# A change to a kernel

A Trainium2 kernel in Tile for eight cores. Each change is traced through the code before it is run; then its result is given, and at the end why.

## The inputs

From the reference program:

~~~python
kernel_name = 'mk_conv_attn_hybrid_d2_conv_nhwc128_r4_942bb1'
~~~

The reference program's inputs, by name, type and shape, before any split over the cores:

~~~text
x: bfloat16 [16, 56, 56, 32]
L0_conv_norm1_g: bfloat16 [32]
L0_conv_norm1_b: bfloat16 [32]
L0_conv_qkv_w: bfloat16 [96, 32]
L0_conv_qkv_b: bfloat16 [96]
L0_conv_out_w: bfloat16 [32, 32]
L0_conv_out_b: bfloat16 [32]
L0_conv_pe_table: bfloat16 [4, 169]
L0_conv_norm2_g: bfloat16 [32]
L0_conv_norm2_b: bfloat16 [32]
L0_conv_mlp_w1: bfloat16 [128, 32]
L0_conv_mlp_b1: bfloat16 [128]
L0_conv_mlp_w2: bfloat16 [32, 128]
L0_conv_mlp_b2: bfloat16 [32]
L1_attn_Wq: bfloat16 [32, 32]
L1_attn_bq: bfloat16 [32]
L1_attn_Wk: bfloat16 [32, 32]
L1_attn_bk: bfloat16 [32]
L1_attn_Wv: bfloat16 [32, 32]
L1_attn_bv: bfloat16 [32]
L1_ffn_gate_w: bfloat16 [16, 32]
L1_ffn_gate_b: bfloat16 [16]
L1_ffn_weight1: bfloat16 [16, 33, 128]
L1_ffn_weight2: bfloat16 [16, 129, 32]
~~~

## The kernel

This version passes the check below.

~~~python
import numpy as np
import ml_dtypes
import concourse.bass as bass
from concourse import mybir
F = mybir.dt.float32
BF = mybir.dt.bfloat16
A = mybir.ActivationFunctionType
O = mybir.AluOpType
X = mybir.AxisListType.X
PSUM = bass.MemoryType.PSUM
NCORES = 8
GRP = [list(range(NCORES))]
def input_shard_spec():
    return {"x": (("core_a", "core_b", "hbm"), None, None, None)}
def _consts():
    cb = {}
    I32 = np.eye(32)
    C = I32 - 1.0 / 32
    cb["ident"] = np.eye(128)
    cb["cblk"] = np.kron(np.eye(4), C)
    cb["vblk"] = np.kron(np.eye(4), np.full((32, 32), 1.0 / 32))
    jr = np.zeros((128, 128))
    for k in range(49):
        jr[k, 48 - k] = 1
        jr[k, 64 + 48 - k] = 1
    jr[64:113] = jr[0:49]
    cb["jrev"] = jr
    om = np.zeros((128, 4, 64))
    for ab in range(2):
        for h in range(4):
            om[ab * 64 : ab * 64 + 49, h, ab * 32 + h * 8 : ab * 32 + h * 8 + 8] = 1
    cb["onesm"] = om.reshape(128, 256)
    bd = np.zeros((128, 4, 32))
    for j in range(4):
        bd[32 * j : 32 * j + 32, j] = 1
    cb["bdmask"] = bd.reshape(128, 128)
    D = np.zeros((128, 32))
    D[:32] = I32
    D[31, :] = -1
    D[:32, 31] = 0
    cb["dmat"] = D
    onec = np.zeros((128, 1))
    onec[31::32] = 1
    cb["onecol"] = np.repeat(onec, 2, axis=1)
    sb = np.zeros((128, 2, 128))
    sb[8, 0] = 1
    sb[10, 1] = 1
    cb["selb"] = sb.reshape(128, 256)
    bd64 = np.zeros((128, 4, 32))
    for j in range(4):
        bd64[16 * j : 16 * j + 16, j] = 1
    cb["bd64"] = bd64.reshape(128, 128)
    cf = {}
    cf["ident"] = np.eye(128)
    cf["avg4"] = np.kron(np.ones((4, 4)) / 4, I32)
    mh = np.zeros((128, 4))
    for p in range(128):
        mh[p, (p % 32) // 8] = 1
    cf["maskh"] = mh
    mj = np.zeros((128, 4))
    for p in range(128):
        mj[p, p // 32] = 1
    cf["maskj"] = mj
    lm = np.zeros((128, 128))
    lm[16:64, :] = -1e30
    lm[0:16, 64:128] = -1e30
    cf["lmask"] = lm
    se = np.zeros((128, 64))
    se[:64] = np.kron(np.ones((4, 4)), np.eye(16))
    cf["sele"] = se
    j8 = np.zeros((128, 4, 8))
    for j in range(4):
        j8[16 * j : 16 * j + 16, j] = 1
    cf["jm8"] = j8.reshape(128, 32)
    return cb, cf
def _pack(d):
    off, o, arrs = {}, 0, []
    for k, v in d.items():
        off[k] = (o, v.shape[1])
        o += v.shape[1]
        arrs.append(v)
    return np.concatenate(arrs, axis=1), off
class K:
    pass
def load_consts(tc, ins, pool, k, _):
    nc = tc.nc
    cb, cf = _consts()
    cbv, cbo = _pack(cb)
    cfv, cfo = _pack(cf)
    cbd = nc.inline_tensor(np.ascontiguousarray(cbv).astype(ml_dtypes.bfloat16), name="cpack_b")
    cfd = nc.inline_tensor(np.ascontiguousarray(cfv).astype(np.float32), name="cpack_f")
    cbt = pool.tile([128, cbv.shape[1]], BF, name="cbt")
    cft = pool.tile([128, cfv.shape[1]], F, name="cft")
    nc.scalar.dma_start(out=cbt[:], in_=cbd[:, :])
    k.xr0 = load_x(tc, ins, pool, 0)
    nc.scalar.dma_start(out=cft[:], in_=cfd[:, :])
    k.b = {n: cbt[:, o : o + w] for n, (o, w) in cbo.items()}
    k.f = {n: cft[:, o : o + w] for n, (o, w) in cfo.items()}
    vr = pool.tile([11, 32], BF, name="vr")
    vr128 = pool.tile([12, 128], BF, name="vr128")
    P = "L0_conv_"
    def row(eng, dst, name, n=32):
        eng.dma_start(out=dst, in_=ins[name][:].rearrange("(a b) -> a b", b=n))
    def load(shape, src, name, eng=nc.scalar):
        t = pool.tile(shape, BF, name=name)
        eng.dma_start(out=t[:], in_=src)
        return t
    row(nc.sync, vr[0:1, :], P + "norm1_g")
    row(nc.sync, vr[1:2, :], P + "norm1_b")
    row(nc.sync, vr[2:5, :], P + "qkv_b")
    row(nc.sync, vr[6:7, :], P + "norm2_g")
    row(nc.sync, vr[5:6, :], P + "out_b")
    row(nc.gpsimd, vr[7:8, :], P + "norm2_b")
    row(nc.gpsimd, vr128[11:12, :], P + "mlp_b1", 128)
    row(nc.gpsimd, vr[8:9, :], P + "mlp_b2")
    row(nc.gpsimd, vr[9:10, :], "L1_attn_bq")
    row(nc.gpsimd, vr[10:11, :], "L1_attn_bv")
    qkvw = load([96, 32], ins[P + "qkv_w"][:, :], "qkvw")
    wo = load([32, 32], ins[P + "out_w"][:, :], "wo")
    w1 = load([128, 32], ins[P + "mlp_w1"][:, :], "w1")
    w2 = load([32, 128], ins[P + "mlp_w2"][:, :], "w2", nc.sync)
    tb = pool.tile([113, 4, 91], BF, name="tb")
    tab = ins[P + "pe_table"]
    for a in range(7):
        src = bass.AP(tab.tensor if hasattr(tab, "tensor") else tab, a, [[13, 7], [169, 4], [1, 85]])
        for o, eng in ((0, nc.sync), (64, nc.scalar)):
            eng.dma_start(out=tb[o + a * 7 : o + a * 7 + 7, :, 0:85], in_=src)
    def later():
        k.raw["aq"] = load([32, 32], ins["L1_attn_Wq"][:, :], "aq", nc.sync)
        k.raw["ak"] = load([32, 32], ins["L1_attn_Wk"][:, :], "ak", nc.sync)
        k.raw["av"] = load([32, 32], ins["L1_attn_Wv"][:, :], "av", nc.sync)
        k.raw["gw"] = load([16, 32], ins["L1_ffn_gate_w"][:, :], "gw", nc.sync)
        k.w1e = load([33, 16, 128], ins["L1_ffn_weight1"][:, :, :].rearrange("e d h -> d e h"), "w1e", nc.sync)
        k.w2e = load([128, 16, 32], ins["L1_ffn_weight2"][:, 0:128, :].rearrange("e h o -> h e o"), "w2e", nc.sync)
        b2e = pool.tile([64, 32], BF, name="b2e")
        for j in range(4):
            nc.sync.dma_start(out=b2e[16 * j : 16 * j + 16, :], in_=ins["L1_ffn_weight2"][:, 128, :])
        k.b2e = b2e
    k.later = later
    k.eps5 = pool.tile([128, 1], F, name="eps5")
    nc.vector.memset(k.eps5[:], 1e-5)
    k.mhalf = pool.tile([128, 16], F, name="mhalf")
    nc.vector.memset(k.mhalf[:], -0.5)
    k.raw = dict(vr=vr, vr128=vr128, qkvw=qkvw, wo=wo, w1=w1, w2=w2, tb=tb)
    return k
def setup(tc, ins, k, pool, ps):
    nc = tc.nc
    vr, vr128, qkvw, wo, w1, w2, tb = (k.raw[n] for n in ("vr", "vr128", "qkvw", "wo", "w1", "w2", "tb"))
    V = nc.vector
    T = nc.tensor
    idb = k.b["ident"]
    bdm = k.b["bdmask"].rearrange("p (j c) -> p j c", j=4)
    def rep4(t, rows, n):
        r = pool.tile([rows, 4, n], BF, name=f"rep{rep4.i}")
        rep4.i += 1
        V.tensor_copy(r[:], t.unsqueeze(1).to_broadcast([rows, 4, n]))
        return r
    rep4.i = 0
    V.tensor_copy(vr128[0:11, :].rearrange("p (j c) -> p j c", j=4), vr[:, :].unsqueeze(1).to_broadcast([11, 4, 32]))
    pt = ps.tile([128, 1024], BF, name="wps", tag="b")
    T.transpose(pt[:, 0:12], vr128[:, :], idb[0:12, 0:12])
    vc = pool.tile([128, 12], F, name="vc")
    vcb = pool.tile([128, 12], BF, name="vcb")
    V.tensor_copy(vc[:], pt[:, 0:12])
    V.tensor_copy(vcb[:], pt[:, 0:12])
    k.vc = vc
    qw4 = rep4(qkvw[:], 96, 32)
    yield
    pt = ps.tile([128, 1024], BF, name="wps", tag="b")
    T.transpose(pt[:, 0:96], qw4[:].rearrange("p j c -> p (j c)"), idb[0:96, 0:96])
    wraw = pool.tile([128, 96], BF, name="wraw")
    wg = pool.tile([128, 96], BF, name="wg")
    V.tensor_copy(wraw[:], pt[:, 0:96])
    V.tensor_scalar(wg[:], pt[:, 0:96], vc[:, 0:1], None, op0=O.mult)
    sq8 = float(1.0 / np.sqrt(8.0))
    def blockdiag(src, name, scale=1.0, dt=BF):
        t = pool.tile([128, 4, 32], dt, name=name)
        V.scalar_tensor_tensor(t[:], src.unsqueeze(1).to_broadcast([128, 4, 32]), scale, bdm, op0=O.mult, op1=O.mult)
        return t[:].rearrange("p j c -> p (j c)")
    k.bdq = blockdiag(wg[:, 0:32], "bdq", sq8)
    k.bdk = blockdiag(wg[:, 32:64], "bdk")
    k.bdv = blockdiag(wg[:, 64:96], "bdv")
    def bc4(ap, n):
        r = rep4(ap, 32, n)
        return r[:].rearrange("p j c -> p (j c)")
    yield
    pf = ps.tile([128, 512], F, name="wpf", tag="b")
    T.matmul(pf[:, 0:1], bc4(wraw[0:32, 0:32], 32), vcb[0:32, 1:2], start=True, stop=True)
    k.biasq = pool.tile([128, 1], F, name="biasq")
    V.tensor_scalar(k.biasq[:], pf[:, 0:1], vc[:, 2:3], sq8, op0=O.add, op1=O.mult)
    yield
    pf = ps.tile([128, 512], F, name="wpf", tag="b")
    T.matmul(pf[0:32, 0:1], wraw[0:32, 64:96], vcb[0:32, 1:2], start=True, stop=True)
    bvt = pool.tile([32, 1], BF, name="bvt")
    V.tensor_scalar(bvt[:], pf[0:32, 0:1], vc[0:32, 4:5], None, op0=O.add)
    yield
    pf = ps.tile([128, 512], F, name="wpf", tag="b")
    T.matmul(pf[:, 0:32], bc4(wo[:, :], 32), k.b["cblk"][0:32, 0:32], start=True, stop=True)
    k.bdo = blockdiag(pf[:, 0:32], "bdo")
    cwo = pool.tile([32, 32], BF, name="cwo")
    V.tensor_copy(cwo[:], pf[0:32, 0:32])
    yield
    pf = ps.tile([128, 512], F, name="wpf", tag="b")
    T.matmul(pf[:, 0:1], bc4(cwo[:, :], 32), bvt[:, :], start=True, stop=False)
    T.matmul(pf[:, 0:1], bc4(k.b["cblk"][0:32, 0:32], 32), vcb[0:32, 5:6], start=False, stop=True)
    k.biaso = pool.tile([128, 1], F, name="biaso")
    V.tensor_copy(k.biaso[:], pf[:, 0:1])
    k.bt = pool.tile([113, 4, 7, 7], BF, name="bt")
    for o in (0, 64):
        V.tensor_copy(k.bt[o : o + 49], tb[o : o + 49].rearrange("p h (r t) -> p h t r", t=13)[:, :, 0:7, :])
    w14 = rep4(w1[:], 128, 32)
    yield
    pt = ps.tile([128, 1024], BF, name="wps", tag="b")
    T.transpose(pt[:, 0:128], w14[:].rearrange("p j c -> p (j c)"), idb)
    w1r = pool.tile([32, 128], BF, name="w1r")
    k.w1g = pool.tile([128, 128], BF, name="w1g")
    V.tensor_copy(w1r[:], pt[0:32, 0:128])
    V.tensor_scalar(k.w1g[:], pt[:, 0:128], vc[:, 6:7], None, op0=O.mult)
    yield
    pf = ps.tile([128, 512], F, name="wpf", tag="b")
    T.matmul(pf[:, 0:1], w1r[:], vcb[0:32, 7:8], start=True, stop=True)
    k.biasm = pool.tile([128, 1], F, name="biasm")
    V.tensor_scalar(k.biasm[:], pf[:, 0:1], vc[:, 11:12], None, op0=O.add)
    yield
    pt = ps.tile([128, 1024], BF, name="wps", tag="b")
    T.transpose(pt[:, 0:32], w2[:], idb[0:32, 0:32])
    aq, ak, av, gw = (k.raw[n] for n in ("aq", "ak", "av", "gw"))
    T.transpose(pt[0:32, 128:160], aq[:], idb[0:32, 0:32])
    T.transpose(pt[0:32, 256:288], ak[:], idb[0:32, 0:32])
    k.w2t = pool.tile([128, 32], BF, name="w2t")
    V.tensor_copy(k.w2t[:], pt[:, 0:32])
    aqt = pool.tile([32, 32], BF, name="aqt")
    akt = pool.tile([32, 32], BF, name="akt")
    V.tensor_copy(aqt[:], pt[0:32, 128:160])
    V.tensor_copy(akt[:], pt[0:32, 256:288])
    s32 = float(1.0 / np.sqrt(32.0))
    yield
    pf = ps.tile([128, 512], F, name="wpf", tag="b")
    akt4 = bc4(akt[:, :], 32)
    T.matmul(pf[:, 0:128], bc4(aqt[:, :], 32), akt4, start=True, stop=True)
    k.a4m = pool.tile([128, 4, 128], BF, name="a4m")
    for j in range(4):
        V.tensor_scalar(k.a4m[:, j, :], pf[:, 0:128], k.f["maskj"][:, j : j + 1], s32, op0=O.mult, op1=O.mult)
    yield
    pf = ps.tile([128, 512], F, name="wpf", tag="b")
    T.matmul(pf[:, 0:1], akt4, vcb[0:32, 9:10], start=True, stop=True)
    k.u = pool.tile([128, 1], F, name="ucol")
    V.tensor_scalar(k.u[:], pf[:, 0:1], s32, None, op0=O.mult)
    yield
    pf = ps.tile([128, 512], F, name="wpf", tag="b")
    T.matmul(pf[:, 0:32], bc4(k.b["dmat"][0:32, :], 32), av[:, :], start=True, stop=True)
    k.w33 = pool.tile([128, 33], BF, name="w33")
    V.tensor_copy(k.w33[:, 0:32], pf[:, 0:32])
    V.tensor_copy(k.w33[:, 32:33], k.b["onecol"][:, 0:1])
    yield
    pf = ps.tile([128, 512], F, name="wpf", tag="b")
    selb = k.b["selb"].rearrange("p (s m) -> p s m", s=2)
    T.matmul(pf[:, 0:32], selb[0:11, 0, :], vr[:, :], start=True, stop=True)
    T.matmul(pf[:, 64:96], selb[0:11, 1, :], vr[:, :], start=True, stop=True)
    k.b2bc = pool.tile([128, 32], F, name="b2bc")
    k.bvbc = pool.tile([128, 32], F, name="bvbc")
    V.tensor_copy(k.b2bc[:], pf[:, 0:32])
    V.tensor_copy(k.bvbc[:], pf[:, 64:96])
    gw4 = rep4(gw[:], 16, 32)
    yield
    pt = ps.tile([128, 1024], BF, name="wps", tag="b")
    T.transpose(pt[:, 0:16], gw4[:].rearrange("p j c -> p (j c)"), idb[0:16, 0:16])
    k.bdg = pool.tile([128, 4, 16], F, name="bdg")
    V.tensor_tensor(k.bdg[:], pt[:, 0:16].unsqueeze(1).to_broadcast([128, 4, 16]), bdm[:, :, 0:16], op=O.mult)
def load_x(tc, ins, pool, img):
    nc = tc.nc
    x = ins["x"]
    xr = pool.tile([112, 28, 32], BF, name=f"xr{img}")
    n = 0
    for c in range(2):
        for half in range(2):
            p0 = c * 56 + half * 28
            cols = [(0, 28, 25)] if half else [(3, 28, 0), (0, 3, 53)]
            rows = [(0, 28, 25)] if c else [(3, 28, 0), (0, 3, 53)]
            for r0, r1, sr in rows:
                for n0, n1, scol in cols:
                    n += 1
                    eng = nc.scalar if img == 0 and n % 2 else nc.sync
                    eng.dma_start(
                        out=xr[p0 + r0 : p0 + r1, n0:n1, :],
                        in_=x[img, sr : sr + r1 - r0, scol : scol + n1 - n0, :],
                    )
    return xr
def load_xu(tc, ins, pool, img):
    nc = tc.nc
    x = ins["x"]
    xu = pool.tile([128, 25, 32], BF, name=f"xu{img}")
    flat = x[img, :, :, :].rearrange("r w c -> (r w) c")
    nc.gpsimd.memset(xu[:, 24, :], 0.0)
    for c in range(2):
        nc.sync.dma_start(out=xu[:, 12 * c : 12 * c + 12, :], in_=flat[1536 * c : 1536 * c + 1536, :].rearrange("(p n) c -> p n c", n=12))
    nc.sync.dma_start(out=xu[0:64, 24, :], in_=flat[3072:3136, :])
    return xu
def together(*gens):
    gens = list(gens)
    while gens:
        for g in list(gens):
            if next(g, gens) is gens:
                gens.remove(g)
        yield
class Stage0:
    def __init__(self, tc, k, st, w, ps, img, vm, xr, xu):
        self.__dict__.update(tc=tc, k=k, st=st, w=w, ps=ps, img=img, vm=vm, xr=xr, xu=xu)
        self.act = img == 0
    def bank(self, name, tag=None, dt=F, n=512):
        return self.ps.tile([128, n], dt, name=name, tag=tag or self.k.tag)
    def copy(self, out, in_):
        nc = self.tc.nc
        nc.scalar.copy(out, in_) if self.act else nc.vector.tensor_copy(out, in_)
    def gn(self):
        nc, k, w = self.tc.nc, self.k, self.w0
        V, S, T, G = nc.vector, nc.scalar, nc.tensor, nc.gpsimd
        idb = k.b["ident"]
        xp = w.tile([112, 7, 4, 32], BF, name="xp", bufs=2)
        V.tensor_copy(xp[:], self.xr[:].rearrange("p (j t) c -> p t j c", j=4))
        yield
        xt_ps = self.bank("xt_ps", dt=BF, n=1024)
        for t in range(7):
            T.transpose(xt_ps[:, 112 * t : 112 * t + 112], xp[:, t, :, :].rearrange("p j c -> p (j c)"), idb[0:112, 0:112])
        stats = w.tile([128, 2, 6], F, name="stats", bufs=2)
        for s in range(2):
            V.bn_stats(stats[:, s, :], xt_ps[:, s * 392 : s * 392 + 392])
        self.xt = w.tile([128, 16, 7, 7], BF, name="xt", bufs=2)
        xv = xt_ps[:, 0:784].rearrange("p (t w r) -> p t w r", t=7, r=7)
        for c in range(2):
            self.copy(self.xt[:, 8 * c : 8 * c + 8].rearrange("p w t r -> p t w r"), xv[:, :, 8 * c : 8 * c + 8, :])
        mv = w.tile([128, 2], F, name="mv", bufs=2)
        V.bn_aggr(mv[:], stats[:])
        me = w.tile([128, 2], F, name="me", bufs=2)
        V.tensor_copy(me[:, 0:1], mv[:, 0:1])
        V.scalar_tensor_tensor(me[:, 1:2], mv[:, 0:1], mv[:, 0:1], mv[:, 1:2], op0=O.mult, op1=O.add)
        yield
        g_ps = self.bank("g_ps")
        T.matmul(g_ps[:, 0:2], k.f["avg4"], me[:], start=True, stop=True)
        gm = w.tile([128, 4], F, name="gm", bufs=2)
        V.tensor_copy(gm[:, 0:2], g_ps[:, 0:2])
        V.tensor_tensor(gm[:, 2:3], gm[:, 0:1], gm[:, 0:1], op=O.mult)
        V.tensor_tensor(gm[:, 3:4], gm[:, 1:2], gm[:, 2:3], op=O.subtract)
        gr = w.tile([128, 2], F, name="gr", bufs=2)
        S.activation(gr[:, 0:1], gm[:, 3:4], A.Ln, bias=k.eps5[:])
        S.activation(gr[:, 1:2], gr[:, 0:1], A.Exp, scale=-0.5)
        self.sc = w.tile([128, 128], BF, name="sc", bufs=2)
        V.tensor_scalar(self.sc[:], k.b["cblk"], gr[:, 1:2], None, op0=O.mult)
        nb = w.tile([128, 1], BF, name="nb", bufs=2)
        V.scalar_tensor_tensor(nb[:], gm[:, 0:1], -1.0, gr[:, 1:2], op0=O.mult, op1=O.mult)
        yield
        cb_ps = self.bank("cb_ps")
        T.matmul(cb_ps[:, 0:1], k.b["cblk"], nb[:], start=True, stop=True)
        self.cbias = w.tile([128, 1], F, name="cbias", bufs=2)
        V.tensor_copy(self.cbias[:], cb_ps[:, 0:1])
    def layernorm(self, zc, bias, out):
        nc, k, w = self.tc.nc, self.k, self.w0
        V, S, T, G = nc.vector, nc.scalar, nc.tensor, nc.gpsimd
        zs = w.tile([128, 392], BF, name="zs", bufs=4)
        sq = w.tile([128, 392], BF, name="sq", bufs=4)
        ln = w.tile([128, 392], F, name="ln", bufs=4)
        rs = w.tile([128, 392], BF, name="rs", bufs=4)
        if self.act:
            S.activation(sq[:], zc[:, 0:392], A.Square, bias=bias)
            V.tensor_scalar(zs[:], zc[:, 0:392], bias, None, op0=O.add)
        else:
            V.tensor_scalar(zs[:], zc[:, 0:392], bias, None, op0=O.add)
            V.tensor_tensor(sq[:], zs[:], zs[:], op=O.mult)
        yield
        vps = self.bank("var_ps")
        T.matmul(vps[:, 0:392], k.b["vblk"], sq[:], start=True, stop=True)
        S.activation(ln[:], vps[:, 0:392], A.Ln, bias=k.eps5[:])
        S.activation(rs[:], ln[:], A.Exp, scale=-0.5)
        V.tensor_tensor(out, zs[:], rs[:], op=O.mult)
    def window(self, c):
        nc, k, w, ps = self.tc.nc, self.k, self.w0, self.ps
        V, S, T, G = nc.vector, nc.scalar, nc.tensor, nc.gpsimd
        zc = self.bank("zc")
        T.matmul(zc[:, 0:392], self.sc[:], self.xt[:].rearrange("p w t r -> p (w t r)")[:, 392 * c : 392 * c + 392], start=True, stop=True)
        hn = w.tile([128, 408], BF, name="hn", bufs=4)
        G.memset(hn[:, 392:408], 0.0)
        yield from self.layernorm(zc, self.cbias[:], hn[:, 0:392])
        yield
        q_ps, k_ps = self.bank("q_ps"), self.bank("k_ps")
        T.matmul(q_ps[:, 0:392], k.bdq, hn[:, 0:392], start=True, stop=True)
        T.matmul(k_ps[:, 0:392], k.bdk, hn[:, 0:392], start=True, stop=True)
        qt = w.tile([128, 392], BF, name="qt", bufs=4)
        if self.act:
            S.activation(qt[:], q_ps[:, 0:392], A.Identity, bias=k.biasq[:])
        else:
            V.tensor_scalar(qt[:], q_ps[:, 0:392], k.biasq[:], None, op0=O.add)
        kt = w.tile([128, 408], BF, name="kt", bufs=4)
        G.memset(kt[:, 392:408], 0.0)
        V.tensor_copy(kt[:, 0:392], k_ps[:, 0:392])
        qbd = w.tile([128, 4, 392], BF, name="qbd", bufs=4)
        for h in range(4):
            V.tensor_scalar(qbd[:, h, :], qt[:], k.f["maskh"][:, h : h + 1], None, op0=O.mult)
        v_ps = self.bank("v_ps")
        for wi in range(8):
            ab, wp = wi % 2, wi // 2
            T.matmul(v_ps[64 * ab : 64 * ab + 64, wp * 128 : wp * 128 + 128], hn[:, wi * 49 : wi * 49 + 64], k.bdv, start=True, stop=True)
        vm = self.vm
        for ab in range(2):
            full = vm[64 * ab : 64 * ab + 49, :]
            dst = bass.AP(full.tensor, full.offset + c * 16 * 256 + ab * 32, [list(full.ap[0]), [256, 16], [72, 4], [1, 8]])
            src = v_ps[64 * ab : 64 * ab + 49, :].rearrange("p (w h d) -> p w h d", h=4, d=8)
            if ab:
                self.copy(dst, src)
            else:
                V.tensor_copy(dst, src)
        yield
        vmv = vm[:].rearrange("p (w h x) -> p w h x", h=4, x=64)
        onesm = k.b["onesm"].rearrange("p (h m) -> p h m", h=4)
        on = w.tile([128, 392], BF, name="on", bufs=4)
        def scores(i2):
            sp = [self.bank(f"sc{j}") for j in range(4)]
            for j in range(4):
                o = 64 * (j % 2)
                bt2 = k.bt[o : o + 49].rearrange("p h t r -> p (h t r)").unsqueeze(1).to_broadcast([49, 2, 196])
                T.matmul(sp[j][:, 0:392], k.b["jrev"][o : o + 49, :], bt2, start=True, stop=False, tile_position=(o, 0), skip_group_check=True)
            for hf in range(2):
                for j in range(4):
                    for ab in range(2):
                        wi = 4 * hf + 2 * i2 + ab
                        T.matmul(
                            sp[j][64 * ab : 64 * ab + 64, hf * 196 : hf * 196 + 196],
                            kt[32 * j : 32 * j + 32, wi * 49 : wi * 49 + 64],
                            qbd[32 * j : 32 * j + 32, :, wi * 49 : wi * 49 + 49],
                            start=False, stop=True, tile_position=(32 * j, 64 * ab), skip_group_check=True,
                        )
            p = w.tile([128, 4, 2, 4, 7, 7], BF, name="pw", bufs=3)
            for j in range(4):
                S.activation(p[:, j].rearrange("p f h t r -> p (f h t r)"), sp[j][:, 0:392], A.Exp)
            return p
        def pv(i2, p):
            oz = self.bank("oz", tag="oz")
            ov = oz[:, 0:196].rearrange("p (r j t) -> p j t r", r=7, j=4)
            zv = oz[:, 196:392].rearrange("p (r j t) -> p j t r", r=7, j=4)
            for j in range(4):
                for h in range(4):
                    for hf in range(2):
                        wp = c * 4 + hf * 2 + i2
                        T.matmul(ov[64 * hf : 64 * hf + 64, j, :, :], vmv[:, wp * 4 + j, h, :], p[:, j, hf, h, :, :],
                                 start=(h == 0), stop=(h == 3), tile_position=(0, 64 * hf), skip_group_check=True)
            for jp in range(2):
                for h in range(4):
                    for hf in range(2):
                        T.matmul(zv[64 * hf : 64 * hf + 64, 2 * jp : 2 * jp + 2, :, :], onesm[:, h, :], p[:, 2 * jp : 2 * jp + 2, hf, h, :, :],
                                 start=(h == 0), stop=(h == 3), tile_position=(0, 64 * hf), skip_group_check=True)
            lz = w.tile([128, 196], F, name="lz", bufs=4)
            rz = w.tile([128, 196], F, name="rz", bufs=4)
            S.activation(lz[:], oz[:, 196:392], A.Ln)
            S.activation(rz[:], lz[:], A.Exp, scale=-1.0)
            V.tensor_tensor(on[:, 196 * i2 : 196 * i2 + 196], oz[:, 0:196], rz[:], op=O.mult)
        p0 = scores(0)
        yield
        p1 = scores(1)
        yield
        pv(0, p0)
        yield
        pv(1, p1)
        yield
        oc = self.bank("oc")
        T.matmul(oc[:, 0:392], k.bdo, on[:], start=True, stop=True)
        h2 = w.tile([128, 392], BF, name="h2", bufs=4)
        yield from self.layernorm(oc, k.biaso[:], h2[:])
        yield
        if not hasattr(self, "gp"):
            self.gp = self.w.tile([128, 3136], BF, name="gp", bufs=2)
        gv = self.gp[:].rearrange("p (i ab r hf c) -> p i ab r hf c", i=4, ab=2, r=7, hf=2)
        for R in range(4):
            hf, ab = R // 2, R % 2
            m_ps = self.bank("m_ps")
            T.matmul(m_ps[:, 0:392], k.w1g[32 * R : 32 * R + 32, :], h2[32 * R : 32 * R + 32, :], start=True, stop=True, tile_position=(32 * R, 0))
            dst = gv[:, 2 * c : 2 * c + 2, ab, :, hf, :]
            src = m_ps[:, 0:392].rearrange("p (i r c) -> p i r c", i=2, r=7)
            if self.act and R % 2:
                S.activation(dst, src, A.Identity, bias=k.biasm[:])
            else:
                V.tensor_scalar(dst, src, k.biasm[:], None, op0=O.add)
            if R % 2:
                yield
    def gelu(self):
        nc, k, w = self.tc.nc, self.k, self.w
        S = nc.scalar
        self.g = w.tile([128, 3200], BF, name="g", bufs=2)
        nc.gpsimd.memset(self.g[:, 3136:3200], 0.0)
        if self.act:
            for c in range(2):
                ins = S.activation(self.g[:, 1568 * c : 1568 * c + 1568], self.gp[:, 1568 * c : 1568 * c + 1568], A.Gelu)
        else:
            ins = S.activation(self.g[:, 0:3136], self.gp[:], A.Gelu)
        with self.tc.issue_after(ins.ins):
            S.preload_act_table_set("natural_log_exp_and_others")
        st, img = self.st, self.img
        self.x1b = st.tile([128, 28, 32], BF, name=f"x1b{img}")
        nc.gpsimd.memset(self.x1b[:, 25:28, :], 0.0)
        self.x1v = st.tile([128, 25, 32], BF, name=f"x1v{img}")
        nc.gpsimd.memset(self.x1v[:, :, 31:32], 1.0)
        self.vh = st.tile([128, 32], BF, name=f"vh{img}")
        self.res = st.tile([128, 25, 32], F, name=f"res{img}")
        self.x1t = [st.tile([128, 3 + c, 128], BF, name=f"x1t{img}_{c}") for c in range(2)]
        self.gt = [st.tile([128, 4 if q < 6 else 1, 128], BF, name=f"gt{img}_{q}") for q in range(7)]
        self.xb = w.tile([128, 25, 32], F, name="xb", bufs=2)
        nc.gpsimd.tensor_tensor(self.xb[:], self.xu[:], k.b2bc[:].unsqueeze(1).to_broadcast([128, 25, 32]), op=O.add)
    def tokens(self, c):
        nc, k, w = self.tc.nc, self.k, self.w
        V, S, T, G = nc.vector, nc.scalar, nc.tensor, nc.gpsimd
        nn = 12 + c
        sl = slice(12 * c, 12 * c + nn)
        g = self.g
        y_ps = self.bank("y_ps")
        for i in range(nn):
            f0 = 1536 * c + i
            ga = g[:, f0 : f0 + 12 * 127 + 1 : 12] if i < 12 else g[:, 3072:3200]
            T.matmul(y_ps[:, i * 32 : i * 32 + 32], ga, k.w2t[:], start=True, stop=True)
        t = w.tile([128, 13, 32], F, name="t", bufs=2)[:, 0:nn, :]
        V.tensor_tensor(t, y_ps[:, 0 : nn * 32].rearrange("p (n c) -> p n c", c=32), self.xb[:, sl, :], op=O.add)
        yield
        sm = w.tile([128, 13], F, name="sm", bufs=2)[:, 0:nn]
        V.tensor_reduce(sm, t, axis=X, op=O.add)
        V.tensor_scalar(sm, sm, 1.0 / 32, None, op0=O.mult)
        tcn = w.tile([128, 13, 32], F, name="tcn", bufs=2)[:, 0:nn, :]
        V.tensor_tensor(tcn, t, sm.unsqueeze(2).to_broadcast([128, nn, 32]), op=O.subtract)
        sq = w.tile([128, 13, 32], F, name="tsq", bufs=2)[:, 0:nn, :]
        if self.act:
            S.activation(sq, tcn, A.Square)
        else:
            G.tensor_tensor(sq, tcn, tcn, op=O.mult)
        vv = w.tile([128, 13], F, name="vv", bufs=2)[:, 0:nn]
        V.tensor_reduce(vv, sq, axis=X, op=O.add)
        rt = w.tile([128, 13], F, name="rt", bufs=2)[:, 0:nn]
        if self.act:
            lt = w.tile([128, 13], F, name="lt", bufs=2)[:, 0:nn]
            S.activation(lt, vv, A.Ln, scale=1.0 / 32, bias=k.eps5[:])
            S.activation(rt, lt, A.Exp, scale=-0.5)
        else:
            V.tensor_scalar(vv, vv, 1.0 / 32, 1e-5, op0=O.mult, op1=O.add)
            G.tensor_tensor(rt, vv, k.mhalf[:, 0:nn], op=O.pow)
        rb = rt.unsqueeze(2).to_broadcast([128, nn, 32])
        V.tensor_tensor(self.x1b[:, sl, :], tcn, rb, op=O.mult)
        yield
        x1t = self.x1t[c]
        tp = self.bank("tp", dt=BF, n=1024)
        nq = 3 + c
        for i in range(nq):
            q = 3 * c + i
            T.transpose(tp[:, 128 * i : 128 * i + 128], self.x1b[:, 4 * q : 4 * q + 4, :].rearrange("p n c -> p (n c)"), k.b["ident"])
        self.copy(x1t[:], tp[:, 0 : 128 * nq].rearrange("p (q m) -> p q m", m=128))
        for i in range(nq):
            q = 3 * c + i
            n4 = 4 if q < 6 else 1
            gps = self.bank("gps")
            for jj in range(n4):
                T.matmul(gps[:, 128 * jj : 128 * jj + 128], k.a4m[:, jj, :], x1t[:, i, :], start=True, stop=True)
            yield
            V.tensor_scalar(self.gt[q][:], gps[:, 0 : 128 * n4].rearrange("p (n m) -> p n m", m=128), k.u[:], None, op0=O.add)
        G.tensor_copy(self.x1v[:, sl, 0:31], self.x1b[:, sl, 0:31])
        if c:
            V.tensor_copy(self.vh[0:64, :], self.x1v[0:64, 24, :])
            V.tensor_copy(self.vh[64:128, :], self.x1v[0:64, 24, :])
        x1 = w.tile([128, 13, 32], F, name="x1", bufs=1)[:, 0:nn, :]
        G.tensor_tensor(x1, tcn, rb, op=O.mult)
        G.tensor_tensor(x1, x1, k.bvbc[:].unsqueeze(1).to_broadcast([128, nn, 32]), op=O.add)
        G.tensor_tensor(self.res[:, sl, :], t, x1, op=O.add)
    def windows(self):
        yield from self.gn()
        yield from together(self.window(0), self.window(1))
    def after(self):
        self.gelu()
        yield
        yield from together(self.tokens(0), self.tokens(1))
    def ktile(self, n):
        jj, q = n % 4, n // 4
        return self.x1t[0 if q < 3 else 1][32 * jj : 32 * jj + 32, q if q < 3 else q - 3, :]
    def gcols(self, B, jj):
        return self.gt[B][32 * jj : 32 * jj + 32, :, :].rearrange("p n q -> p (n q)")
class Attn:
    def __init__(self, tc, k, st, w, ps, s0):
        self.__dict__.update(tc=tc, k=k, st=st, w=w, ps=ps, s0=s0, img=s0.img)
        img = self.img
        nc = tc.nc
        self.t2 = st.tile([128, 28, 32], F, name=f"t2_{img}")
        nc.gpsimd.memset(self.t2[:, 24:28, :], 0.0)
        self.x2b = w.tile([128, 28, 32], BF, name="x2b", bufs=2)
        self.L = w.tile([64, 896], F, name="L", bufs=2)
        self.cand = w.tile([64, 56], F, name="cand", bufs=2)
    def units(self):
        us = []
        for B in range(6):
            us += [(B, [[(n, 0, 512)] for n in range(3 * i, 3 * i + 3)]) for i in range(8)]
            if B % 2 == 0:
                us.insert(len(us) - 2, (B, None))
        bks = [[(4 * q + jj, 64 * q, 64) for q in range(6)] for jj in range(4)]
        us += [(6, bks[0:3]), (6, None), (6, bks[3:4])]
        return us
    def scores(self, B, bks):
        nc, k, w, ps, s0 = self.tc.nc, self.k, self.w, self.ps, self.s0
        S, T = nc.scalar, nc.tensor
        s = k.slots(ps)
        if bks is None:
            k24 = s0.x1t[1][0:32, 3, 0:64]
            ph = w.tile([128, 512], BF, name="ph", bufs=2)
            self.ph[B] = ph
            if B < 6:
                self.ph[B + 1] = ph
                for hb in range(2):
                    T.matmul(s[64 * hb : 64 * hb + 64, 0, :], k24, s0.gcols(B + hb, 0), start=True, stop=True,
                             tile_position=(0, 64 * hb), skip_group_check=True)
                S.activation(ph[:], s[:, 0, :], A.Exp)
            else:
                T.matmul(s[0:64, 0, 0:64], k24, s0.gcols(6, 0)[:, 0:64], start=True, stop=True, tile_position=(0, 0))
                S.activation(ph[0:64, 0:64], s[0:64, 0, 0:64], A.Exp)
            return None
        p = w.tile([128, 3, 512], BF, name="p", bufs=5)
        for b, bk in enumerate(bks):
            for n, c0, cn in bk:
                T.matmul(s[:, b, c0 : c0 + cn], s0.ktile(n), s0.gcols(B, n % 4)[:, 0:cn], start=True, stop=True, tile_position=(32 * (n % 4), 0))
        nb, cc = len(bks), bks[0][-1][1] + bks[0][-1][2]
        S.activation(p[:, 0:nb, 0:cc], s[:, 0:nb, 0:cc], A.Exp)
        return p
    def pv(self, B, bks, p, last):
        T = self.tc.nc.tensor
        s0 = self.s0
        nq = 512 if B < 6 else 64
        if B not in self.acc:
            self.acc[B] = self.ps.tile([128, 512], F, name="acc", tag="acc")
        acc = self.acc[B]
        for b, bk in enumerate(bks):
            for n, c0, cn in bk:
                cg = n % 4
                T.matmul(acc[32 * cg : 32 * cg + 32, 0:nq], s0.x1v[:, n, :], p[:, b, c0 : c0 + cn], start=(n < 4), stop=(n >= 21),
                         tile_position=(0, 32 * cg), skip_group_check=True)
        if last:
            hb = B % 2
            T.matmul(acc[0:32, 0:nq], s0.vh[64 * hb : 64 * hb + 64, :], self.ph[B][64 * hb : 64 * hb + 64, 0:nq], start=False, stop=True,
                     tile_position=(64 * hb, 0), skip_group_check=True)
    def stream(self):
        us = self.units()
        self.ph, self.acc, self.posts, self.lag = {}, {}, [], 4
        pend = []
        for i, (B, bks) in enumerate(us):
            p = self.scores(B, bks)
            if len(pend) == 2:
                self.retire(pend.pop(0))
            self.step_post()
            if p is not None:
                pend.append((B, bks, p, i + 1 == len(us) or us[i + 1][0] != B))
            yield
        self.lag = 1
        for u in pend:
            self.retire(u)
        while self.posts:
            self.step_post()
            yield
    def retire(self, pend):
        B, bks, p, last = pend
        self.pv(*pend)
        if last:
            self.posts.append(self.post(B))
            next(self.posts[-1])
    def step_post(self):
        if self.posts and next(self.posts[0], self) is self:
            self.posts.pop(0)
    def post(self, B):
        nc, k, w, ps, s0 = self.tc.nc, self.k, self.w, self.ps, self.s0
        V, S, T, G = nc.vector, nc.scalar, nc.tensor, nc.gpsimd
        nq = 512 if B < 6 else 64
        acc = self.acc[B]
        accs = w.tile([128, 512], BF, name="accs", bufs=2)
        V.tensor_copy(accs[:, 0:nq], acc[:, 0:nq])
        yield
        pjt = ps.tile([128, 512], F, name="pj", tag=k.tag)
        pj = pjt[:, 0:132].rearrange("p (n c) -> p n c", c=33)
        rc = w.tile([128, 4], F, name="rc", bufs=2)
        tm = w.tile([128, 4, 32], F, name="tm", bufs=2)
        t2, res = self.t2, s0.res
        if B < 6:
            for nn in range(4):
                T.matmul(pj[:, nn, :], accs[:, 128 * nn : 128 * nn + 128], k.w33[:], start=True, stop=True)
            V.reciprocal(rc[:], pj[:, :, 32])
            V.tensor_tensor(tm[:], pj[:, :, 0:32], rc[:].unsqueeze(2).to_broadcast([128, 4, 32]), op=O.mult)
            V.tensor_tensor(t2[:, 4 * B : 4 * B + 4, :], tm[:], res[:, 4 * B : 4 * B + 4, :], op=O.add)
        else:
            T.matmul(pj[0:64, 0, :], accs[:, 0:64], k.w33[:], start=True, stop=True)
            V.reciprocal(rc[0:64, 0:1], pj[0:64, 0, 32:33])
            V.scalar_tensor_tensor(t2[0:64, 24, :], pj[0:64, 0, 0:32], rc[0:64, 0:1], res[0:64, 24, :], op0=O.mult, op1=O.add)
        t = t2[:, 4 * B : 4 * B + 4, :]
        sm = w.tile([128, 4], F, name="asm", bufs=2)
        V.tensor_reduce(sm[:], t, axis=X, op=O.add)
        V.tensor_scalar(sm[:], sm[:], 1.0 / 32, None, op0=O.mult)
        tcn = w.tile([128, 4, 32], F, name="atcn", bufs=2)
        V.tensor_tensor(tcn[:], t, sm[:].unsqueeze(2).to_broadcast([128, 4, 32]), op=O.subtract)
        sq = w.tile([128, 4, 32], F, name="atsq", bufs=2)
        V.tensor_tensor(sq[:], tcn[:], tcn[:], op=O.mult)
        vv = w.tile([128, 4], F, name="avv", bufs=2)
        V.tensor_reduce(vv[:], sq[:], axis=X, op=O.add)
        V.tensor_scalar(vv[:], vv[:], 1.0 / 32, 1e-5, op0=O.mult, op1=O.add)
        rt = w.tile([128, 4], F, name="art", bufs=2)
        G.tensor_tensor(rt[:], vv[:], k.mhalf[:, 0:4], op=O.pow)
        x2 = w.tile([128, 4, 32], F, name="x2", bufs=2)
        V.tensor_tensor(x2[:], tcn[:], rt[:].unsqueeze(2).to_broadcast([128, 4, 32]), op=O.mult)
        G.tensor_copy(self.x2b[:, 4 * B : 4 * B + 4, :], x2[:])
        for _ in range(self.lag):
            yield
        tp = ps.tile([128, 512], F, name="tp2", tag=k.tag)
        T.transpose(tp[:, 0:128], x2[:].rearrange("p n c -> p (n c)"), k.f["ident"])
        x2t = w.tile([128, 128], F, name="x2t", bufs=2)
        V.tensor_copy(x2t[:], tp[:, 0:128])
        yield
        lp = ps.tile([128, 512], F, name="lp", tag=k.tag)
        T.matmul(lp[0:64, 0:128], k.bdg[:].rearrange("p j e -> p (j e)"), x2t[:], start=True, stop=True)
        Lb = self.L[:, 128 * B : 128 * B + 128]
        if B < 6:
            V.tensor_copy(Lb, lp[0:64, 0:128])
        else:
            V.tensor_tensor(Lb, lp[0:64, 0:128], k.f["lmask"][0:64, :], op=O.add)
        V.max(self.cand[:, 8 * B : 8 * B + 8], Lb)
    def experts(self):
        nc, k, w, ps, img = self.tc.nc, self.k, self.w, self.ps, self.img
        V, S, T, G = nc.vector, nc.scalar, nc.tensor, nc.gpsimd
        L, t2, x2b = self.L, self.t2, self.x2b
        def bank(name):
            return ps.tile([128, 512], F, name=name, tag=k.tag)
        cand = w.tile([64, 8], F, name="cand8", bufs=2)
        V.max(cand[:], self.cand[:])
        cx = w.tile([64, 4, 8], F, name="cx", bufs=2)
        V.tensor_tensor(cx[:], cand[:].unsqueeze(1).to_broadcast([64, 4, 8]), k.f["jm8"][0:64, :].rearrange("p (j m) -> p j m", j=4), op=O.mult)
        cps = bank("cps")
        T.matmul(cps[0:64, 0:32], k.f["sele"][0:64, :], cx[:].rearrange("p j m -> p (j m)"), start=True, stop=True)
        top = w.tile([64, 8], F, name="top", bufs=2)
        V.max(top[:], cps[0:64, 0:32])
        nmx = w.tile([64, 1], F, name="nmx", bufs=2)
        V.tensor_scalar(nmx[:], top[:, 0:1], -1.0, None, op0=O.mult)
        E = w.tile([64, 896], F, name="E")
        zs = w.tile([64, 1], F, name="zsum", bufs=2)
        S.activation(E[:], L[:], A.Exp, bias=nmx[:], accum_out=zs[:])
        Mw = w.tile([64, 896], BF, name="Mw")
        V.scalar_tensor_tensor(Mw[:], L[:], top[:, 7:8], E[:], op0=O.is_ge, op1=O.mult)
        yield
        zp = bank("zp")
        T.matmul(zp[0:64, 0:1], k.f["sele"][0:64, :], zs[:], start=True, stop=True)
        rz = w.tile([64, 1], F, name="rz64", bufs=2)
        V.reciprocal(rz[:], zp[0:64, 0:1])
        dz = w.tile([64, 64], BF, name="dz", bufs=2)
        V.tensor_scalar(dz[:], k.f["ident"][0:64, 0:64], rz[:], None, op0=O.mult)
        yield
        mt_ps = bank("mt_ps")
        for q in range(7):
            T.matmul(mt_ps[:, 64 * q : 64 * q + 64], Mw[:, 128 * q : 128 * q + 128], dz[:], start=True, stop=True)
        mt = w.tile([128, 448], BF, name="mt")
        V.tensor_copy(mt[:], mt_ps[:, 0:448])
        yield
        pp = bank("pp")
        for n in range(25):
            T.matmul(pp[0:32, 0:16], x2b[:, n, :], mt[:, 16 * n : 16 * n + 16], start=(n == 0), stop=(n == 24))
        pl = w.tile([33, 16], BF, name="pl")
        G.memset(pl[32:33, :], 1.0)
        V.tensor_copy(pl[0:32, :], pp[0:32, 0:16])
        yield
        hp = bank("hp")
        for e in range(16):
            T.matmul(hp[:, e : e + 1], k.w1e[:, e, :], pl[:, e : e + 1], start=True, stop=True)
        hT = w.tile([128, 16], BF, name="hT")
        ins = S.activation(hT[:], hp[:, 0:16], A.Gelu)
        if img == 0:
            with self.tc.issue_after(ins.ins):
                S.preload_act_table_set("natural_log_exp_and_others")
        yield
        op = bank("op")
        for e in range(16):
            T.matmul(op[0:32, e : e + 1], k.w2e[:, e, :], hT[:, e : e + 1], start=True, stop=True)
        oT4 = w.tile([32, 4, 16], F, name="oT4")
        V.tensor_copy(oT4[:], op[0:32, 0:16].unsqueeze(1).to_broadcast([32, 4, 16]))
        yield
        rp = bank("rp")
        T.matmul(rp[0:64, 0:128], oT4[:].rearrange("p j e -> p (j e)"), k.f["ident"][0:32, 0:32].unsqueeze(1).to_broadcast([32, 4, 32]), start=True, stop=True)
        ob = w.tile([64, 4, 32], F, name="ob")
        V.tensor_tensor(ob[:], rp[0:64, 0:128].rearrange("p (j c) -> p j c", j=4), k.b2e[:].unsqueeze(1).to_broadcast([64, 4, 32]), op=O.add)
        rs = w.tile([64, 4, 32], BF, name="rsS")
        V.scalar_tensor_tensor(rs[:], ob[:], rz[:], k.b["bd64"][0:64, :].rearrange("p (j c) -> p j c", j=4), op0=O.mult, op1=O.mult)
        yield
        fin = self.st.tile([128, 28, 32], BF, name=f"fin{img}")
        for q0, q1 in ((0, 4), (4, 7)):
            dp = bank("dp")
            for q in range(q0, q1):
                T.matmul(dp[:, 128 * (q - q0) : 128 * (q - q0) + 128], Mw[:, 128 * q : 128 * q + 128], rs[:].rearrange("p j c -> p (j c)"), start=True, stop=True)
            V.tensor_tensor(fin[:, 4 * q0 : 4 * q1, :], t2[:, 4 * q0 : 4 * q1, :], dp[:, 0 : 128 * (q1 - q0)].rearrange("p (n c) -> p n c", c=32), op=O.add)
        self.fin = fin
def body(tc, ins, sink):
    nc = tc.nc
    k = K()
    with tc.sbuf_pool(name="st", bufs=1) as st, tc.sbuf_pool(name="w", bufs=1) as w:
        class PS:
            def __init__(self, pool, bufs):
                self.pool, self.bufs = pool, bufs
            def tile(self, shape, dt, name, tag):
                return self.pool.tile(shape, dt, name=name, tag=tag, bufs=self.bufs[tag])
        nc.scalar.preload_act_table_set("natural_log_exp_and_others")
        load_consts(tc, ins, st, k, [])
        xus = [load_xu(tc, ins, st, 0)]
        k.later()
        xrs = [k.xr0, load_x(tc, ins, st, 1)]
        xus.append(load_xu(tc, ins, st, 1))
        end = object()
        with tc.tile_pool(name="ps0", bufs=1, space=PSUM) as ps_, tc.sbuf_pool(name="w0", bufs=1) as w0:
            vms = []
            for i in range(2):
                vm = w0.tile([128, 32 * 4 * 64], BF, name=f"vm{i}")
                nc.vector.memset(vm[:].bitcast(mybir.dt.uint32), 0)
                vms.append(vm)
            k.tag = "b"
            ps = PS(ps_, {"b": 6, "oz": 2})
            s0, s1 = (Stage0(tc, k, st, w, ps, i, vms[i], xrs[i], xus[i]) for i in range(2))
            s0.w0 = s1.w0 = w0
            su = setup(tc, ins, k, st, ps)
            def img0():
                yield from s0.windows()
                yield from s0.after()
            g0, g1 = img0(), s1.windows()
            next(g0)
            next(su)
            live = [g0, su]
            n = 0
            while live:
                for g in list(live):
                    if next(g, end) is end:
                        live.remove(g)
                n += 1
                if n == 3:
                    live.append(g1)
        with tc.tile_pool(name="ps1", bufs=1, space=PSUM) as ps_, tc.sbuf_pool(name="w1", bufs=1) as w1:
            k.tag = "m"
            ps = PS(ps_, {"s": 2, "acc": 1, "m": 1})
            s0.ps = s1.ps = ps
            k.slots = lambda ps: ps.tile([128, 3, 512], F, name="s", tag="s")
            def finish(at):
                yield from at.experts()
                sink(tc, at.img, at.fin, w1)
            at0, at1 = (Attn(tc, k, st, w1, ps, s) for s in (s0, s1))
            def weave(main, side, every=1):
                live = True
                for i, _ in enumerate(main):
                    if live and i % every == 0:
                        live = next(side, end) is not end
                for _ in side:
                    pass
            weave(at0.stream(), s1.after())
            weave(at1.stream(), finish(at0))
            for _ in finish(at1):
                pass
def gather_sink(outs):
    out = outs[0]
    def sink(tc, i, fin, st):
        nc = tc.nc
        every = st.tile([128, 8, 800], BF, name=f"every{i}")
        finf = fin[:, 0:25, :].rearrange("p n c -> p (n c)")
        with tc.collective(replica_groups=GRP, shared_outs=[every[:]], sems=1) as cc:
            (recv,) = cc.sems
            cc.remote_dma_broadcast_einops(every[:], finf, remote_sem=recv, repeat="R p f -> S p R f")
            cc.wait_inc(recv, 16, acquire=[every[:]])
        ov = out[:, :, :, :].rearrange("(r i) h w c -> i r (h w c)", i=2)[i]
        for c in range(2):
            nc.sync.dma_start(out=ov[:, 49152 * c : 49152 * c + 49152].rearrange("r (p f) -> p r f", p=128), in_=every[:, :, 384 * c : 384 * c + 384])
        nc.scalar.dma_start(out=ov[:, 3072 * 32 :].rearrange("r (p f) -> p r f", p=64), in_=every[0:64, :, 768:800])
    return sink
def kernel(tc, ins, outs):
    body(tc, ins, gather_sink(outs))
~~~

## The check

Each version is built for the chip and then run in the instruction-level simulator with its race detector on. The run must end, and the outputs must be finite and agree with the reference within bounds. A version can fail by a data race, a semaphore race, a deadlock, NaN or inf, wrong values, a read of memory that it has not written, or a refusal by the build. The simulator fills memory that was never written with NaN and refuses most reads of bytes that still belong to an earlier tile. Tile gives a tile its slot at its first write; tiles of one tag take their slots in the order in which the code first writes them, while other ready work may be reordered; a deadlock over slots is found when the kernel is built.

## Change 1, to the kernel above

~~~diff
--- before.py
+++ after.py
@@ -796,59 +796,61 @@
                 self.pool, self.bufs = pool, bufs
             def tile(self, shape, dt, name, tag):
                 return self.pool.tile(shape, dt, name=name, tag=tag, bufs=self.bufs[tag])
-        nc.scalar.preload_act_table_set("natural_log_exp_and_others")
-        load_consts(tc, ins, st, k, [])
-        xus = [load_xu(tc, ins, st, 0)]
-        k.later()
-        xrs = [k.xr0, load_x(tc, ins, st, 1)]
-        xus.append(load_xu(tc, ins, st, 1))
-        end = object()
-        with tc.tile_pool(name="ps0", bufs=1, space=PSUM) as ps_, tc.sbuf_pool(name="w0", bufs=1) as w0:
-            vms = []
-            for i in range(2):
-                vm = w0.tile([128, 32 * 4 * 64], BF, name=f"vm{i}")
-                nc.vector.memset(vm[:].bitcast(mybir.dt.uint32), 0)
-                vms.append(vm)
-            k.tag = "b"
-            ps = PS(ps_, {"b": 6, "oz": 2})
-            s0, s1 = (Stage0(tc, k, st, w, ps, i, vms[i], xrs[i], xus[i]) for i in range(2))
-            s0.w0 = s1.w0 = w0
-            su = setup(tc, ins, k, st, ps)
-            def img0():
-                yield from s0.windows()
-                yield from s0.after()
-            g0, g1 = img0(), s1.windows()
-            next(g0)
-            next(su)
-            live = [g0, su]
-            n = 0
-            while live:
-                for g in list(live):
-                    if next(g, end) is end:
-                        live.remove(g)
-                n += 1
-                if n == 3:
-                    live.append(g1)
-        with tc.tile_pool(name="ps1", bufs=1, space=PSUM) as ps_, tc.sbuf_pool(name="w1", bufs=1) as w1:
-            k.tag = "m"
-            ps = PS(ps_, {"s": 2, "acc": 1, "m": 1})
-            s0.ps = s1.ps = ps
-            k.slots = lambda ps: ps.tile([128, 3, 512], F, name="s", tag="s")
-            def finish(at):
-                yield from at.experts()
-                sink(tc, at.img, at.fin, w1)
-            at0, at1 = (Attn(tc, k, st, w1, ps, s) for s in (s0, s1))
-            def weave(main, side, every=1):
-                live = True
-                for i, _ in enumerate(main):
-                    if live and i % every == 0:
-                        live = next(side, end) is not end
-                for _ in side:
+        EN = mybir.EngineType
+        with tc.manual_schedule(engines={EN.PE, EN.Activation, EN.DVE, EN.Pool}):
+            nc.scalar.preload_act_table_set("natural_log_exp_and_others")
+            load_consts(tc, ins, st, k, [])
+            xus = [load_xu(tc, ins, st, 0)]
+            k.later()
+            xrs = [k.xr0, load_x(tc, ins, st, 1)]
+            xus.append(load_xu(tc, ins, st, 1))
+            end = object()
+            with tc.tile_pool(name="ps0", bufs=1, space=PSUM) as ps_, tc.sbuf_pool(name="w0", bufs=1) as w0:
+                vms = []
+                for i in range(2):
+                    vm = w0.tile([128, 32 * 4 * 64], BF, name=f"vm{i}")
+                    nc.vector.memset(vm[:].bitcast(mybir.dt.uint32), 0)
+                    vms.append(vm)
+                k.tag = "b"
+                ps = PS(ps_, {"b": 6, "oz": 2})
+                s0, s1 = (Stage0(tc, k, st, w, ps, i, vms[i], xrs[i], xus[i]) for i in range(2))
+                s0.w0 = s1.w0 = w0
+                su = setup(tc, ins, k, st, ps)
+                def img0():
+                    yield from s0.windows()
+                    yield from s0.after()
+                g0, g1 = img0(), s1.windows()
+                next(g0)
+                next(su)
+                live = [g0, su]
+                n = 0
+                while live:
+                    for g in list(live):
+                        if next(g, end) is end:
+                            live.remove(g)
+                    n += 1
+                    if n == 3:
+                        live.append(g1)
+            with tc.tile_pool(name="ps1", bufs=1, space=PSUM) as ps_, tc.sbuf_pool(name="w1", bufs=1) as w1:
+                k.tag = "m"
+                ps = PS(ps_, {"s": 2, "acc": 1, "m": 1})
+                s0.ps = s1.ps = ps
+                k.slots = lambda ps: ps.tile([128, 3, 512], F, name="s", tag="s")
+                def finish(at):
+                    yield from at.experts()
+                    sink(tc, at.img, at.fin, w1)
+                at0, at1 = (Attn(tc, k, st, w1, ps, s) for s in (s0, s1))
+                def weave(main, side, every=1):
+                    live = True
+                    for i, _ in enumerate(main):
+                        if live and i % every == 0:
+                            live = next(side, end) is not end
+                    for _ in side:
+                        pass
+                weave(at0.stream(), s1.after())
+                weave(at1.stream(), finish(at0))
+                for _ in finish(at1):
                     pass
-            weave(at0.stream(), s1.after())
-            weave(at1.stream(), finish(at0))
-            for _ in finish(at1):
-                pass
 def gather_sink(outs):
     out = outs[0]
     def sink(tc, i, fin, st):
~~~

### Trace

1. The diff has one hunk, in `body`.
   - It adds `EN = mybir.EngineType` and `with tc.manual_schedule(engines={EN.PE, EN.Activation, EN.DVE, EN.Pool}):`.
   - It indents everything from `preload_act_table_set` to the last `finish(at1)` under that line.
   - No tile, shape, index, tag, buffer count, operand or DMA changes. PSUM tags remain `{"b": 6, "oz": 2}` in ps0 and `{"s": 2, "acc": 1, "m": 1}` in ps1.
   - What changes is who orders the instructions of TensorE, ScalarE, VectorE and GpSimd. The name and argument say that the written order stands on those four; SP is not listed.

2. Indentation first. Was any statement lost or moved out of its loop? `live.append(g1)` is still under `if n == 3:` inside `while live`. The `pass` is still under `for _ in side`, and the last `pass` under `for _ in finish(at1)`. The two PSUM pools still close one after the other. The text is the same program, and space is unchanged: ps1 takes 2*3 + 1 + 1 = 8 banks, and ps0 takes 6 + 2 = 8.

3. Races. Does fixing the order drop any wait? Tile still derives dependencies from tile accesses, and the block adds no semaphores by hand. The Trainium skill's overview page says that engines have their own instruction streams and meet only through semaphores. So a fixed order per engine removes no ordering between engines. No new unordered pair of accesses follows from the text.

4. Slots under a fixed order. A tile takes its slot at its first write, and must wait until the previous tile in that slot has had its last reader. If every tile's last reader is written before the next first write of that slot, the written order can never wait on itself. So the question is whether some tile is still awaiting a reader, in the code's order, when the next tile of a full tag is first written. The places to look at are PSUM tiles held across a `yield`.

5. Tag "acc", one slot. `retire` calls `pv`, and if `last` it calls `next(self.posts[-1])`, which runs `V.tensor_copy(accs[:, 0:nq], acc[:, 0:nq])` up to the first yield. The next block's `pv` is written after that. Closed by that `next`.

6. Tag "s", two slots. `scores` writes `s` with TensorE and reads it with `S.activation(p...)` or `S.activation(ph...)` before returning. No `s` tile crosses a yield. The `p` tile has five buffers, with at most two pending beside the one just made. Closed.

7. Tag "oz" and the windows in ps0. `pv` reads `oz` through `lz` and `V.tensor_tensor(on...)` in the same call. `zc`, `q_ps`, `k_ps`, `v_ps`, the four `sc` tiles and `m_ps` all have their readers before the following yield. Setup's `pt` and `pf` also have readers before the next yield. These close within their chunk.

8. `tokens` has one PSUM tile that does cross a yield:
   `gps = self.bank("gps")`, then `T.matmul(gps[...], k.a4m[:, jj, :], ...)`, then `yield`, then `V.tensor_scalar(self.gt[q][:], gps[...], ...)`.
   For image 0 this runs in ps0, where the tag "b" has six slots. Two `gps` tiles held by the two token generators leave four for the image 1 windows. Nothing certain is shown here.

9. For image 1, `weave(at0.stream(), s1.after())` runs in ps1, after `k.tag = "m"` and `s0.ps = s1.ps = ps`. There `bank` uses tag "m", with one slot. `together(self.tokens(0), self.tokens(1))` steps both generators once per round. The yields match: round 1 ends after `t`, round 2 after `x1b`, round 3 at the first `gps`. In rounds 1 and 2, `y_ps` is written and read by VectorE before the yield, so those rounds close.

10. Round 3 written out:
   - tokens(0): TensorE writes `tp`(0) with three transposes. `self.copy(x1t[:], tp...)` has `self.act = img == 0` False, so VectorE copies it. TensorE then writes `gps`(0) with four matmuls, and the generator yields. The reader of `gps`(0), the `V.tensor_scalar` into `gt[0]`, is not yet written.
   - tokens(1): TensorE writes `tp`(1) with four transposes, also tag "m". Its slot is the one `gps`(0) holds. Then VectorE copies `tp`(1) into `x1t[1]`. TensorE then writes `gps`(1), and the generator yields.
   - round 4, tokens(0): VectorE now has `V.tensor_scalar(self.gt[0][:], gps(0) ...)`.

11. Can that be executed in order? The TensorE queue holds gps(0) matmuls, then tp(1) transposes. The tp(1) transposes wait for the release of `gps`(0), meaning the `gt[0]` instruction on VectorE. The VectorE queue holds the copy of tp(1) ahead of the `gt[0]` instruction. The copy waits for the tp(1) transposes. So the transposes wait for `gt[0]`, `gt[0]` waits behind the copy, and the copy waits for the transposes: a cycle. The Trainium skill's PSUM page says that the VectorE queue is strict FIFO, and its TensorE page says that only weight loads are pulled ahead, so hardware cannot step around it.

12. Why does this not stop the version before? There, VectorE's order was free: `gt[0]` is ready once the gps(0) matmuls finish, so it can be placed ahead of the copy of tp(1), which is not ready. First writes of "m" remain in code order either way. The added line takes away just that freedom, on both TensorE and VectorE.

13. `experts` reads each `bank` tile before its yield and is clean.

14. Weighing. No race, value change or space change appears. The slot cycle in round 3 of image 1's tokens depends on no timing: one slot, two queues and a fixed order. It holds if the block keeps the written order, as its name says. The forecast is a deadlock over tag "m", found when the kernel is built. The remaining doubt is whether the block fixes the order strictly, or whether the builder refuses it for some other reason.

Verdict before the run: it deadlocks (chance of passing: 10 in 100).

### Result

The version deadlocked.

~~~text
concourse.bass_interp.DeadlockException: Deadlock detected!
Tile pw_1009 (needed by I-1010, InstActivation from kernel.py::433) is waiting for a slot of tag 'pw' (without tag= or offset=, a tile's tag is its name) of pool 'w0' (bufs=3); all of that tag's slots are held by pw_904, pw_934, pw_980.
Tile wpf_1027 (needed by I-1028, InstMatmult from kernel.py::258) is waiting for a slot of tag 'b' of pool 'ps0' (bufs=6); all of that tag's slots are held by m_ps_1018, m_ps_1024, sc0_985, sc1_986, sc2_987, sc3_988.
If the tiles on a line above must be live at the same time, raise bufs= for their tag or give some of them another tag.
Core 0, ins I-1011, InstActivation from kernel.py::433 deadlocked waiting for instruction I-1010, InstActivation from kernel.py::433 to start in instruction I-1011
Core 0, ins I-1012, InstActivation from kernel.py::433 deadlocked waiting for instruction I-1011, InstActivation from kernel.py::433 to start in instruction I-1012
Core 0, ins I-1020, InstActivation from kernel.py::478 deadlocked waiting for instruction I-1013, InstActivation from kernel.py::433 to start in instruction I-1020
Core 0, ins I-1026, InstActivation from kernel.py::478 deadlocked waiting for instruction I-1020, InstActivation from kernel.py::478 to start in instruction I-1026
Core 0, ins I-1029, InstMatmult from kernel.py::259 deadlocked waiting for instruction I-1028, InstMatmult from kernel.py::258 to start in instruction I-1029
Core 0, ins I-1032, InstTensorCopy from kernel.py::262 deadlocked waiting for instruction I-1028, InstMatmult from kernel.py::258 to complete in instruction I-1032
Core 0, ins I-1032, InstTensorCopy from kernel.py::262 deadlocked waiting for instruction I-1029, InstMatmult from kernel.py::259 to complete in instruction I-1032
Core 0, ins I-1033, InstTensorCopy from kernel.py::263 deadlocked waiting for instruction I-1029, InstMatmult from kernel.py::259 to complete in instruction I-1033
[cut]
~~~

## Trying a fix

The message shows a fault that step 7 passed over. `together` writes `scores(0)` of both image 1 windows, then `scores(1)` of both, before any `pv`. pw_904, pw_934 and pw_980 fill `bufs=3`; I-1010 wants pw_1009. ScalarE stops, so sc0_985 to sc3_988 stay unread. The next round's two `m_ps` readers, I-1020 and I-1026, stand behind it. All six "b" slots are held, and setup's I-1028 blocks TensorE ahead of the `pv` that frees pw_904. The `manual_schedule` line set this off. Four `pw` slots are needed: image 0's tiles have been read by then. `ln` is read in its own chunk, so two slots there pay the space. Step 10's `gps` across a `yield` remains and needs its reader before it. The message is cut.

~~~diff
--- before.py
+++ after.py
@@ -359,5 +359,5 @@
         zs = w.tile([128, 392], BF, name="zs", bufs=4)
         sq = w.tile([128, 392], BF, name="sq", bufs=4)
-        ln = w.tile([128, 392], F, name="ln", bufs=4)
+        ln = w.tile([128, 392], F, name="ln", bufs=2)
         rs = w.tile([128, 392], BF, name="rs", bufs=4)
         if self.act:
@@ -429,5 +429,5 @@
                             start=False, stop=True, tile_position=(32 * j, 64 * ab), skip_group_check=True,
                         )
-            p = w.tile([128, 4, 2, 4, 7, 7], BF, name="pw", bufs=3)
+            p = w.tile([128, 4, 2, 4, 7, 7], BF, name="pw", bufs=4)
             for j in range(4):
                 S.activation(p[:, j].rearrange("p f h t r -> p (f h t r)"), sp[j][:, 0:392], A.Exp)
@@ -551,8 +551,8 @@
             q = 3 * c + i
             n4 = 4 if q < 6 else 1
+            yield
             gps = self.bank("gps")
             for jj in range(n4):
                 T.matmul(gps[:, 128 * jj : 128 * jj + 128], k.a4m[:, jj, :], x1t[:, i, :], start=True, stop=True)
-            yield
             V.tensor_scalar(self.gt[q][:], gps[:, 0 : 128 * n4].rearrange("p (n m) -> p n m", m=128), k.u[:], None, op0=O.add)
         G.tensor_copy(self.x1v[:, sl, 0:31], self.x1b[:, sl, 0:31])
~~~

Four `pw` slots hold both windows' two tiles, and no PSUM tile now crosses a `yield`, so the written order closes every slot of "b" and "m". Space is unchanged: one more `pw` costs 3136 bytes per partition, two fewer `ln` give 3136 back. Yield counts stay, so the rounds align as before. The other tags recounted stay within their buffers. The remaining risk is a fault in the collective or a DMA under the fixed order; a pass is likely. Chance of passing: 84 in 100.

The patched version passed the check.

The run confirms that the patched order builds and passes in the simulator; it was not run on a chip. The three hunks ran together, so the moved `yield` is not proven alone. This cures the fault and gives up two `ln` buffers and the `yield` between the `gps` matmuls and their reader. "no PSUM tile now crosses a `yield`" is false: `acc` does, safely, as step 5 shows. Writing `pv(0, p0)` before `scores(1)` would be another place to mend.

## Why change 1 failed

The slot rules stated with the check decide the case: under a written order, the engine that makes a tile's first write stalls while its tag has no free slot, in SBUF as in PSUM, and the build deadlocks when the read that would free a slot cannot be reached past that stall. Fewer slots than tiles is not enough by itself: image 0's windows also wrote four `pw` tiles over three slots before their first `pv`, and that part of the order went through. Before the change the order was free: `pv` writes tag "oz", so its matmuls could run ahead of setup's matmul that had no "b" slot, and release a `pw` tile.

On a chip. The build stops while the instructions are being ordered, so no program exists and nothing reaches a chip.

The trace in hindsight. The outcome came by a wrong cause: the trace blamed tag "m" in ps1, while the message names `pw` in w0 and "b" in ps0. The slot rule of step 4 and the cycle of steps 10 and 11 decided the forecast.

Step 4, "The places to look at are PSUM tiles held across a `yield`", is false: the SBUF tile `pw` crosses yields too. Step 7, "These close within their chunk", is false for the `sc` tiles: their readers are written in the chunk, but the exps into the fourth `pw` tile cannot start until `pv(0, p0)`, a chunk later, frees a slot. It is false too for the `m_ps` tiles that ScalarE reads behind those exps. Step 14, "a deadlock over tag "m"", is false as the reported failure.

The cycle in steps 10 and 11 follows from the code, but it lies after the reported stop and was not run alone. The patched version lacks it: the `yield` now stands before `gps = self.bank("gps")`, so the `V.tensor_scalar` into `gt` follows its matmuls with no `yield` between.

The result settles step 14's doubt: the block does fix the order.

To carry over. When a change fixes the written order of engines, count for every tag, SBUF ones included, the tiles first written before the earliest one's last reader is written, and follow what the stalled engine holds until that reader's turn comes.
